# Vector-engine ordering of the expert-FFN hidden stage, and one helper for the first-step tests, in a software-pipelined decoder layer

A Trainium2 kernel in raw Bass, reviewed for correctness before it was run.

## The reference

~~~python
import numpy as np
import jax
import jax.numpy as jnp
def _softmax(x, axis=-1):
    return jax.nn.softmax(x, axis=axis)
def _gelu(x):
    return jax.nn.gelu(x, approximate=True)
def _silu(x):
    return jax.nn.silu(x)
def _sigmoid(x):
    return jax.nn.sigmoid(x)
def _layernorm(x, axis=-1, eps=1e-05):
    m = jnp.mean(x, axis=axis, keepdims=True)
    v = jnp.var(x, axis=axis, keepdims=True)
    return (x - m) / jnp.sqrt(v + eps)
def _scatter_add(tgt, idx, src, axis=0):
    return tgt.at[idx].add(src)
def _segment_sum(src, seg, n):
    return jax.ops.segment_sum(src, seg, n)
kernel_name = 'mk_decoder_postln_d1_seqx_r4_8b5b1a'
def setup_inputs(seed: int=0):
    np.random.seed(seed)
    _w = jnp.asarray
    def _rec_inputs():
        import jax
        import jax.numpy as jnp
        _rk = jax.random.key(seed)
        x = 7.22e-05 + 1 * jax.random.normal(jax.random.fold_in(_rk, 1), (16, 256, 256), jnp.float32)
        _lenS = 256 - jax.random.randint(jax.random.fold_in(_rk, 7), (16,), 0, max(1, 256 // 4) + 1, jnp.int32)
        _lenS2 = 256 - jax.random.randint(jax.random.fold_in(_rk, 8), (16,), 0, max(1, 256 // 4) + 1, jnp.int32)
        _ctx_768P = jax.random.normal(jax.random.fold_in(_rk, 11), (16, 16, 192), jnp.float32)
        _ctx_768c = jax.random.dirichlet(jax.random.fold_in(_rk, 511), 0.3 * jnp.ones((16,), jnp.float32), (16, 256))
        _ctx_768t = jnp.einsum('bsk,bkd->bsd', _ctx_768c, _ctx_768P)
        _ctx_768t = _ctx_768t * jax.lax.rsqrt(jnp.mean(jnp.square(_ctx_768t)) + 1e-12) * 0.953939
        ctx_768 = -0.000191848 + 0.999787 * (_ctx_768t + 0.3 * jax.random.normal(jax.random.fold_in(_rk, 611), (16, 256, 192), jnp.float32))
        return (x, ctx_768)
    x, ctx_768 = _rec_inputs()
    def _L0_attn_setup():
        import jax, jax.numpy as jnp
        import numpy as np
        L, B, D = (512, 8, 256)
        key = jax.random.key(seed)
        ks = jax.random.split(key, 10)
        s = 0.02
        return {'x': jax.random.normal(ks[0], (L, B, D), jnp.float32), 'mu_k': jax.random.uniform(ks[1], (D,), jnp.float32), 'mu_v': jax.random.uniform(ks[2], (D,), jnp.float32), 'mu_r': jax.random.uniform(ks[3], (D,), jnp.float32), 'Wk': jax.random.normal(ks[4], (D, D), jnp.float32) * s, 'Wv': jax.random.normal(ks[5], (D, D), jnp.float32) * s, 'Wr': jax.random.normal(ks[6], (D, D), jnp.float32) * s, 'W_out': jax.random.normal(ks[7], (D, D), jnp.float32) * s, 'w': jax.random.uniform(ks[8], (D,), jnp.float32), 'u': jax.random.uniform(ks[9], (D,), jnp.float32)}
    _L0_attn_all = _L0_attn_setup()
    _L0_attn_in = {k: v for k, v in _L0_attn_all.items() if k in ('mu_k', 'mu_v', 'mu_r', 'Wk', 'Wv', 'Wr', 'W_out', 'w', 'u')}
    del _L0_attn_all
    def _L0_xattn_setup():
        import jax, jax.numpy as jnp
        import numpy as np
        NUM_HEADS = 16
        CLAMP = 10000.0
        key = jax.random.key(seed)
        ks = jax.random.split(key, 8)
        B, Nq, Nkv, Cq, Ckv = (4, 512, 512, 256, 192)
        s_q = 1.0 / np.sqrt(Cq)
        s_kv = 1.0 / np.sqrt(Ckv)
        return {'query': jax.random.normal(ks[0], (B, Nq, Cq), jnp.float32), 'key_value': jax.random.normal(ks[1], (B, Nkv, Ckv), jnp.float32), 'Wq': jax.random.normal(ks[2], (Cq, Cq), jnp.float32) * s_q, 'bq': jnp.zeros((Cq,), jnp.float32), 'Wk': jax.random.normal(ks[3], (Ckv, Cq), jnp.float32) * s_kv, 'bk': jnp.zeros((Cq,), jnp.float32), 'Wv': jax.random.normal(ks[4], (Ckv, Cq), jnp.float32) * s_kv, 'bv': jnp.zeros((Cq,), jnp.float32), 'Wo': jax.random.normal(ks[5], (Cq, Cq), jnp.float32) * s_q, 'bo': jnp.zeros((Cq,), jnp.float32)}
    _L0_xattn_all = _L0_xattn_setup()
    _L0_xattn_in = {k: v for k, v in _L0_xattn_all.items() if k in ('Wq', 'bq', 'Wk', 'bk', 'Wv', 'bv', 'Wo', 'bo')}
    del _L0_xattn_all
    def _L0_ffn_setup():
        import jax, jax.numpy as jnp
        import numpy as np
        B, S, H = (2, 256, 256)
        E, F = (16, 128)
        G, TOPK_G, TOPK = (4, 2, 4)
        N_SHARED = 2
        ROUTE_SCALE = 1.0
        FS = N_SHARED * F
        def _gate(x, w_gate):
            T = x.shape[0]
            scores = jax.nn.sigmoid(x @ w_gate.T)
            sv = scores.reshape(T, G, E // G)
            group_scores = jax.lax.top_k(sv, 2)[0].sum(-1)
            top_groups = jax.lax.top_k(group_scores, TOPK_G)[1]
            allowed = jnp.zeros((T, G), dtype=bool).at[jnp.arange(T)[:, None], top_groups].set(True)
            masked = jnp.where(allowed[:, :, None], sv, -jnp.inf).reshape(T, E)
            _, idx = jax.lax.top_k(masked, TOPK)
            w = jnp.take_along_axis(scores, idx, axis=1)
            w = w / (w.sum(-1, keepdims=True) + 1e-06) * ROUTE_SCALE
            return (w, idx)
        def _swiglu(x, w1, w3, w2):
            return jax.nn.silu(x @ w1.T) * (x @ w3.T) @ w2.T
        key = jax.random.key(seed)
        ks = jax.random.split(key, 8)
        scale = 0.02
        return {'hidden_states': jax.random.normal(ks[0], (B, S, H), dtype=jnp.float32), 'w_gate': jax.random.normal(ks[1], (E, H), dtype=jnp.float32) * scale, 'w1_e': jax.random.normal(ks[2], (E, F, H), dtype=jnp.float32) * scale, 'w3_e': jax.random.normal(ks[3], (E, F, H), dtype=jnp.float32) * scale, 'w2_e': jax.random.normal(ks[4], (E, H, F), dtype=jnp.float32) * scale, 'w1_s': jax.random.normal(ks[5], (FS, H), dtype=jnp.float32) * scale, 'w3_s': jax.random.normal(ks[6], (FS, H), dtype=jnp.float32) * scale, 'w2_s': jax.random.normal(ks[7], (H, FS), dtype=jnp.float32) * scale}
    _L0_ffn_all = _L0_ffn_setup()
    _L0_ffn_in = {k: v for k, v in _L0_ffn_all.items() if k in ('w_gate', 'w1_e', 'w3_e', 'w2_e', 'w1_s', 'w3_s', 'w2_s')}
    del _L0_ffn_all
    return {'x': x, 'ctx_768': ctx_768, 'L0_attn_mu_k': _L0_attn_in['mu_k'], 'L0_attn_mu_v': _L0_attn_in['mu_v'], 'L0_attn_mu_r': _L0_attn_in['mu_r'], 'L0_attn_Wk': _L0_attn_in['Wk'], 'L0_attn_Wv': _L0_attn_in['Wv'], 'L0_attn_Wr': _L0_attn_in['Wr'], 'L0_attn_W_out': _L0_attn_in['W_out'], 'L0_attn_w': _L0_attn_in['w'], 'L0_attn_u': _L0_attn_in['u'], 'L0_xattn_Wq': _L0_xattn_in['Wq'], 'L0_xattn_bq': _L0_xattn_in['bq'], 'L0_xattn_Wk': _L0_xattn_in['Wk'], 'L0_xattn_bk': _L0_xattn_in['bk'], 'L0_xattn_Wv': _L0_xattn_in['Wv'], 'L0_xattn_bv': _L0_xattn_in['bv'], 'L0_xattn_Wo': _L0_xattn_in['Wo'], 'L0_xattn_bo': _L0_xattn_in['bo'], 'L0_ffn_w_gate': _L0_ffn_in['w_gate'], 'L0_ffn_w1_e': _L0_ffn_in['w1_e'], 'L0_ffn_w3_e': _L0_ffn_in['w3_e'], 'L0_ffn_w2_e': _L0_ffn_in['w2_e'], 'L0_ffn_w1_s': _L0_ffn_in['w1_s'], 'L0_ffn_w3_s': _L0_ffn_in['w3_s'], 'L0_ffn_w2_s': _L0_ffn_in['w2_s']}
def reference(x, ctx_768, L0_attn_mu_k, L0_attn_mu_v, L0_attn_mu_r, L0_attn_Wk, L0_attn_Wv, L0_attn_Wr, L0_attn_W_out, L0_attn_w, L0_attn_u, L0_xattn_Wq, L0_xattn_bq, L0_xattn_Wk, L0_xattn_bk, L0_xattn_Wv, L0_xattn_bv, L0_xattn_Wo, L0_xattn_bo, L0_ffn_w_gate, L0_ffn_w1_e, L0_ffn_w3_e, L0_ffn_w2_e, L0_ffn_w1_s, L0_ffn_w3_s, L0_ffn_w2_s):
    import jax
    import jax.numpy as jnp
    def _L0_attn_ref(x, mu_k, mu_v, mu_r, Wk, Wv, Wr, W_out, w, u):
        import jax, jax.numpy as jnp
        import numpy as np
        L, B, D = (512, 8, 256)
        Lx = x.shape[0]
        x_prev = jnp.concatenate([jnp.zeros_like(x[:1]), x[:-1]], axis=0)
        k = (mu_k * x + (1.0 - mu_k) * x_prev) @ Wk.T
        v = (mu_v * x + (1.0 - mu_v) * x_prev) @ Wv.T
        r = (mu_r * x + (1.0 - mu_r) * x_prev) @ Wr.T
        w_neg = -jnp.exp(w)
        exp_w = jnp.exp(w_neg)
        t = jnp.arange(Lx, dtype=x.dtype)
        ewp = jnp.exp(w_neg[None, :] * t[:, None])
        exp_k = jnp.exp(k)
        exp_k_v = exp_k * v
        n = 2 * Lx
        f_ewp = jnp.fft.rfft(ewp, n=n, axis=0)[:, None, :]
        f_ek = jnp.fft.rfft(exp_k, n=n, axis=0)
        f_ekv = jnp.fft.rfft(exp_k_v, n=n, axis=0)
        conv_ek = jnp.fft.irfft(f_ewp * f_ek, axis=0)[:Lx]
        conv_ekv = jnp.fft.irfft(f_ewp * f_ekv, axis=0)[:Lx]
        denominator = conv_ek
        numerator = conv_ekv
        exp_u = jnp.exp(u)
        denominator_out = (denominator - exp_k) / exp_w + exp_k * exp_u
        numerator_out = (numerator - exp_k_v) / exp_w + exp_k_v * exp_u
        return jax.nn.sigmoid(r) * numerator_out / denominator_out @ W_out.T
    def _L0_xattn_ref(query, key_value, Wq, bq, Wk, bk, Wv, bv, Wo, bo):
        import jax, jax.numpy as jnp
        import numpy as np
        NUM_HEADS = 16
        CLAMP = 10000.0
        B, Nq, Cq = query.shape
        Nkv = key_value.shape[1]
        H = NUM_HEADS
        D = Cq // H
        scale = D ** (-0.5)
        q = (query @ Wq + bq).reshape(B, Nq, H, D).transpose(0, 2, 1, 3)
        k = (key_value @ Wk + bk).reshape(B, Nkv, H, D).transpose(0, 2, 1, 3)
        v = (key_value @ Wv + bv).reshape(B, Nkv, H, D).transpose(0, 2, 1, 3)
        attn = jnp.einsum('bhqd,bhkd->bhqk', q, k) * scale
        attn = jnp.clip(attn, -CLAMP, CLAMP)
        attn = jax.nn.softmax(attn, axis=-1)
        attn = jnp.where(jnp.any(jnp.isnan(attn)), jnp.asarray(1.0 / Nkv, attn.dtype), attn)
        x = jnp.einsum('bhqk,bhkd->bqhd', attn, v).reshape(B, Nq, Cq)
        return x @ Wo + bo
    def _L0_ffn_ref(hidden_states, w_gate, w1_e, w3_e, w2_e, w1_s, w3_s, w2_s):
        import jax, jax.numpy as jnp
        import numpy as np
        B, S, H = (2, 256, 256)
        E, F = (16, 128)
        G, TOPK_G, TOPK = (4, 2, 4)
        N_SHARED = 2
        ROUTE_SCALE = 1.0
        FS = N_SHARED * F
        def _gate(x, w_gate):
            T = x.shape[0]
            scores = jax.nn.sigmoid(x @ w_gate.T)
            sv = scores.reshape(T, G, E // G)
            group_scores = jax.lax.top_k(sv, 2)[0].sum(-1)
            top_groups = jax.lax.top_k(group_scores, TOPK_G)[1]
            allowed = jnp.zeros((T, G), dtype=bool).at[jnp.arange(T)[:, None], top_groups].set(True)
            masked = jnp.where(allowed[:, :, None], sv, -jnp.inf).reshape(T, E)
            _, idx = jax.lax.top_k(masked, TOPK)
            w = jnp.take_along_axis(scores, idx, axis=1)
            w = w / (w.sum(-1, keepdims=True) + 1e-06) * ROUTE_SCALE
            return (w, idx)
        def _swiglu(x, w1, w3, w2):
            return jax.nn.silu(x @ w1.T) * (x @ w3.T) @ w2.T
        shape = hidden_states.shape
        x = hidden_states.reshape(-1, H)
        weights, idx = _gate(x, w_gate)
        combine = (jax.nn.one_hot(idx, E, dtype=x.dtype) * weights[..., None]).sum(1)
        g = jax.nn.silu(jnp.einsum('th,efh->tef', x, w1_e))
        u = jnp.einsum('th,efh->tef', x, w3_e)
        routed = jnp.einsum('tef,ehf,te->th', g * u, w2_e, combine)
        shared = _swiglu(x, w1_s, w3_s, w2_s)
        return (routed + shared).reshape(shape)
    x = _layernorm(x + _L0_attn_ref(x, L0_attn_mu_k, L0_attn_mu_v, L0_attn_mu_r, L0_attn_Wk, L0_attn_Wv, L0_attn_Wr, L0_attn_W_out, L0_attn_w, L0_attn_u), axis=-1)
    x = _layernorm(x + _L0_xattn_ref(x, ctx_768, L0_xattn_Wq, L0_xattn_bq, L0_xattn_Wk, L0_xattn_bk, L0_xattn_Wv, L0_xattn_bv, L0_xattn_Wo, L0_xattn_bo), axis=-1)
    x = _layernorm(x + _L0_ffn_ref(x, L0_ffn_w_gate, L0_ffn_w1_e, L0_ffn_w3_e, L0_ffn_w2_e, L0_ffn_w1_s, L0_ffn_w3_s, L0_ffn_w2_s), axis=-1)
    return x
_drawn_inputs = setup_inputs
def setup_inputs(seed=0):
    import zlib
    import numpy as np
    out = dict(_drawn_inputs(seed))
    spreads = {'L0_xattn_bq': (0.0, 0.1),
     'L0_xattn_bk': (0.0, 0.1),
     'L0_xattn_bv': (0.0, 0.1),
     'L0_xattn_bo': (0.0, 0.1)}
    factors = {}
    for name, (base, spread) in spreads.items():
        noise = np.random.default_rng([zlib.crc32(name.encode()), seed]).standard_normal(out[name].shape)
        drawn = base * np.exp(spread * noise) if base else spread * noise
        out[name] = jnp.asarray(drawn.astype(out[name].dtype))
    for name, factor in factors.items():
        out[name] = (out[name] * factor).astype(out[name].dtype)
    return out
~~~

## The kernel before

This version failed with a data race:

~~~text
RaceCondition: Single-core race (core 0)
WRITE(t1) without proper synchronization with prior op READ(t1) which is DVE instruction #2496, but this WRITE is only synchronized with DVE instructions through #2495.
Prior Instruction I-4289 : DVE TensorTensor wait:S[p_y]>=255 out=[dt.float32@hid_set:[[1024, 128], [1, 512]]] in=[dt.float32@t1_set:[[512, 128], [1, 512]], dt.float32@bU_set:[[512, 128], [1, 512]]] op=AluOpType.mult  update:S[d_h]++1
Current Instruction I-4291 : DVE TensorScalarPtr wait:S[a_tg]>=137 out=[dt.float32@t1_set:[[512, 128], [1, 512]]] in=[dt.float32@tg_set:[[512, 128], [1, 512]], 1, dt.float32@bG_set:[[512, 128], [1, 512]]] op0=AluOpType.add reverse0=False op1=AluOpType.mult reverse1=False apply_transpose=False is_tensor_scalar_addr=False is_scalar_tensor_tensor=True is_tensor_tensor_scan=False negate_second_output=False  update:S[d_t1]++1
~~~

~~~python
from contextlib import ExitStack
import numpy as np
import concourse.bass as bass
from concourse import mybir
F32 = mybir.dt.float32
ACT = mybir.ActivationFunctionType
ALU = mybir.AluOpType
AX = mybir.AxisListType
P = 128
L, TOK, D = 16, 256, 256
CKV = 192
CP = CKV // 2
NT = TOK // P
ND = D // P
HEADS, HD = 16, 16
HG = P // HD
E, F = 16, 128
GROUPS, TOPG, TOPK = 4, 2, 4
EG = E // GROUPS
PAIRS = E // 2 + 1
SCALE = float(HD) ** -0.5
CLAMP = 10000.0
EPS = 1e-5
VBLOCK = HG * (P + HD)
class Step:
    def __init__(self, i, off):
        self.i, self.off = i, off
        self.l = 2 * i + off
        self.half = i + off // 2
        self.par = off % 2
    def plus(self, k):
        return Step(self.i, self.off + k)
class Event:
    def __init__(self, sem, per):
        self.sem, self.per = sem, per
    def wait(self, eng, step, k=None):
        eng.wait_ge(self.sem, step.l * self.per + (self.per if k is None else k))
VECS = ["mu_k", "mu_v", "mu_r", "w", "u", "bq", "bk"]
def decoder_layer(nc, x, xT, ctxT, vecs, rows, wproj, wctx, w1, w3, w2, wg, ident, sel, parity, below, out):
    with ExitStack() as ctx:
        def sb(name, shape, dt=F32):
            return ctx.enter_context(nc.sbuf_tensor(name, shape, dt))
        def bank(name):
            return ctx.enter_context(nc.psum_tensor(name, [P, 512], F32))
        def sem(name):
            return ctx.enter_context(nc.semaphore(name))
        def event(name, per=1):
            return Event(sem(name), per)
        Wp = sb("Wp", [P, 6, ND, D])
        WK, WV, WR, WOUT, WQ, WO = range(6)
        Wc = sb("Wc", [CP, 2, 2, D])
        W1 = sb("W1", [P, ND, 2 * PAIRS * F])
        W3 = sb("W3", [P, ND, 2 * PAIRS * F])
        W2 = sb("W2", [P, 2 * PAIRS, D])
        Wg = sb("Wg", [P, ND, E])
        idn = sb("idn", [P, P])
        selh = sb("selh", [HEADS, ND, P])
        par_mask = sb("par_mask", [P, 2])
        lower = sb("lower", [P, E, E])
        vec = sb("vec", [P, len(VECS), ND])
        bv_row = sb("bv_row", [P, D])
        bo_row = sb("bo_row", [P, D])
        decay = sb("decay", [P, ND])
        ew = sb("ew", [P, ND])
        eu = sb("eu", [P, ND])
        qscale = sb("qscale", [P, 2])
        qbias = sb("qbias", [P, 2, ND])
        mhalf = sb("mhalf", [P, NT])
        xTs = sb("xTs", [P, 2, ND, TOK])
        xs = sb("xs", [P, 2, NT, D])
        cT = sb("cT", [CP, 2, 2, TOK])
        dx = sb("dx", [P, ND, TOK])
        mix = sb("mix", [P, 3, ND, TOK])
        ek = sb("ek", [P, ND, TOK])
        ekv = sb("ekv", [P, ND, TOK])
        thr = sb("thr", [P, ND, TOK])
        den = sb("den", [P, ND, TOK])
        num = sb("num", [P, ND, TOK])
        Sd = sb("Sd", [P, ND, TOK])
        Sn = sb("Sn", [P, ND, TOK])
        wkv = sb("wkv", [P, ND, TOK])
        z1 = sb("z1", [P, NT, D])
        x1 = sb("x1", [P, NT, D])
        x1T = sb("x1T", [P, ND, TOK])
        x1b = sb("x1b", [P, 2, NT, D])
        QT = sb("QT", [P, 2, 2, ND, TOK])
        KT = sb("KT", [P, 2, ND, TOK])
        Vs = sb("Vs", [P, NT, D])
        Vz = sb("Vz", [P, NT, ND * VBLOCK])
        Sc = sb("Sc", [P, 2, NT, TOK])
        nmx = sb("nmx", [P, HEADS, NT])
        Pr = sb("Pr", [P, 2, NT, TOK])
        rs = sb("rs", [P, NT, HEADS])
        rr = sb("rr", [P, NT, HEADS])
        PT = sb("PT", [P, 2, NT, TOK])
        rT = sb("rT", [HEADS, TOK])
        Rb = sb("Rb", [P, ND, TOK])
        aoT = sb("aoT", [P, ND, TOK])
        z2 = sb("z2", [P, NT, D])
        gth = sb("gth", [P, NT * E])
        sc = sb("sc", [P, NT, E])
        pair = sb("pair", [P, NT * GROUPS, 6])
        gsum = sb("gsum", [P, NT, GROUPS])
        ggt = sb("ggt", [P, NT, GROUPS, GROUPS])
        geq = sb("geq", [P, NT, GROUPS, GROUPS])
        grank = sb("grank", [P, NT, GROUPS])
        gok = sb("gok", [P, NT, GROUPS])
        msk = sb("msk", [P, NT, E])
        egt = sb("egt", [P, NT, E, E])
        eeq = sb("eeq", [P, NT, E, E])
        erank = sb("erank", [P, NT, E])
        wsel = sb("wsel", [P, NT, E])
        wsum = sb("wsum", [P, NT])
        wrec = sb("wrec", [P, NT])
        x2 = sb("x2", [P, 2, NT, D])
        x2T = sb("x2T", [P, 2, ND, TOK])
        comb = sb("comb", [P, 2, NT, E])
        tg = sb("tg", [P, 2, TOK])
        t1 = sb("t1", [P, 2, TOK])
        hid = sb("hid", [P, 2, 2, TOK])
        acc = sb("acc", [P, NT, D])
        yo = sb("yo", [P, 2, NT, D])
        st = sb("st", [P, 3, NT, 6])
        mv = sb("mv", [P, 3, NT, 2])
        vpe = sb("vpe", [P, 3, NT])
        rstd = sb("rstd", [P, 3, NT])
        bG, bU, bY0, bY1, bS, bT, bO, bM = (bank(n) for n in ("bG", "bU", "bY0", "bY1", "bS", "bT", "bO", "bM"))
        bY = [bY0, bY1]
        def cols(b, n=2):
            return b[:, :].rearrange("p (n c) -> p n c", n=n)
        s_att = sem("s_att")
        s_ffn = sem("s_ffn")
        s_const = sem("s_const")
        s_zero = sem("s_zero")
        s_ew = sem("s_ew")
        s_decay = sem("s_decay")
        s_qs = sem("s_qs")
        s_qb = sem("s_qb")
        s_in = [sem("s_in0"), sem("s_in1")]
        s_out = [sem("s_out0"), sem("s_out1")]
        d_dx = event("d_dx")
        d_mix = event("d_mix", 3)
        p_kvr = event("p_kvr", 3)
        a_ek = event("a_ek")
        d_ekv = event("d_ekv")
        a_thr = event("a_thr")
        d_den = event("d_den", 2)
        d_state = event("d_state", 2)
        d_wkv = event("d_wkv", 2)
        p_wout = event("p_wout")
        d_z1 = event("d_z1")
        d_x1 = event("d_x1")
        g_x1b = event("g_x1b")
        p_x1T = event("p_x1T")
        a_x1T = event("a_x1T")
        p_q = event("p_q")
        a_q = event("a_q")
        p_k = event("p_k")
        a_k = event("a_k")
        p_v = event("p_v")
        a_v = event("a_v")
        g_v = event("g_v")
        d_st = [event(f"d_st{n}") for n in range(3)]
        d_mv = [event(f"d_mv{n}") for n in range(3)]
        d_vpe = [event(f"d_vpe{n}") for n in range(3)]
        g_rstd = [event(f"g_rstd{n}") for n in range(3)]
        p_s = event("p_s", HEADS)
        d_clip = event("d_clip", HEADS)
        d_max = event("d_max", HEADS)
        a_exp = event("a_exp", HEADS)
        p_t = event("p_t", HEADS)
        a_pt = event("a_pt", HEADS)
        p_av = event("p_av", HEADS)
        d_rr = event("d_rr")
        p_rT = event("p_rT")
        a_rT = event("a_rT")
        p_R = event("p_R")
        a_R = event("a_R")
        d_ao = event("d_ao")
        p_wo = event("p_wo")
        d_z2 = event("d_z2")
        d_x2 = event("d_x2")
        p_x2T = event("p_x2T")
        a_x2T = event("a_x2T")
        p_gate = event("p_gate")
        a_gate = event("a_gate")
        d_gate = event("d_gate", 13)
        p_g = event("p_g", PAIRS)
        p_u = event("p_u", PAIRS)
        a_tg = event("a_tg", PAIRS)
        d_t1 = event("d_t1", PAIRS)
        d_h = event("d_h", PAIRS)
        p_y = event("p_y", 2 * PAIRS - 1)
        d_acc = event("d_acc", 2 * PAIRS - 1)
        d_yo = event("d_yo")
        block = ctx.enter_context(nc.Block())
        def bodies(eng, body):
            body(Step(0, -1), True, False, False)
            body(Step(0, 0), True, True, False)
            with eng.Fori(0, (L - 2) // 2) as i:
                body(Step(i, 1), True, True, True)
                body(Step(i, 2), True, True, True)
            body(Step(L // 2, -1), False, True, True)
            body(Step(L // 2, 0), False, False, True)
        @block.sync
        def _(sp):
            def load(step, first=False):
                p = step.par
                sp.dma_start(xTs[:, p], xT[bass.ds(step.l, 1)].rearrange("a (j p) t -> p (a j) t", p=P)).then_inc(s_in[p], 16)
                sp.dma_start(cT[:, p], ctxT[bass.ds(step.l, 1)].rearrange("a (j p) t -> p (a j) t", p=CP)).then_inc(s_in[p], 16)
                sp.dma_start(xs[:, p], x[bass.ds(step.l, 1)].rearrange("a (t p) d -> p (a t) d", p=P)).then_inc(s_in[p], 16)
            sp.dma_start(vec[:, :, :], vecs).then_inc(s_const, 16)
            sp.dma_start(par_mask[:, :], parity).then_inc(s_const, 16)
            load(Step(0, 0))
            sp.dma_start(Wp[:, :, :, :], wproj.rearrange("w (j p) d -> p w j d", p=P)).then_inc(s_att, 16)
            sp.dma_start(Wc[:, :, :, :], wctx.rearrange("w (j p) d -> p w j d", p=CP)).then_inc(s_att, 16)
            sp.dma_start(idn[:, :], ident).then_inc(s_const, 16)
            sp.dma_start(bv_row[:, :], rows[0]).then_inc(s_const, 16)
            sp.dma_start(bo_row[:, :], rows[1]).then_inc(s_const, 16)
            sp.dma_start(selh[:, :, :], sel).then_inc(s_const, 16)
            sp.dma_start(lower[:, :, :], below).then_inc(s_const, 16)
            sp.dma_start(Wg[:, :, :], wg.rearrange("(j p) e -> p j e", p=P)).then_inc(s_const, 16)
            sp.dma_start(W1[:, :, :], w1.rearrange("(j p) f -> p j f", p=P)).then_inc(s_ffn, 16)
            sp.dma_start(W3[:, :, :], w3.rearrange("(j p) f -> p j f", p=P)).then_inc(s_ffn, 16)
            sp.dma_start(W2[:, :, :], w2.rearrange("c p h -> p c h")).then_inc(s_ffn, 16)
            def body(s, A, B, C):
                a, c = s.plus(1), s.plus(-1)
                if A and not (isinstance(a.l, int) and a.l == L - 1):
                    d_mix.wait(sp, a)
                    load(a.plus(1))
                if C:
                    d_yo.wait(sp, c)
                    sp.dma_start(out[bass.ds(c.l, 1)].rearrange("a (t p) d -> p (a t) d", p=P), yo[:, c.par]).then_inc(s_out[c.par], 16)
            body(Step(0, -1), True, False, False)
            sp.wait_ge(s_zero, 1)
            body(Step(0, 0), True, True, False)
            with sp.Fori(0, (L - 4) // 2) as i:
                body(Step(i, 1), True, True, True)
                body(Step(i, 2), True, True, True)
            body(Step((L - 4) // 2, 1), True, True, True)
            body(Step((L - 4) // 2, 2), True, True, True)
            body(Step(L // 2, -1), False, True, True)
            body(Step(L // 2, 0), False, False, True)
            for p in range(2):
                sp.wait_ge(s_out[p], 16 * L // 2)
        @block.tensor
        def _(pe):
            mm = pe.matmul
            def proj(dst, w, src, n):
                for m in range(ND):
                    for j in range(n):
                        last = mm(dst[:, m, :], w[:, j, m * P:(m + 1) * P], src[:, j, :], start=(j == 0), stop=(j == n - 1))
                return last
            def token_proj(dst, w, src, n):
                for t in range(NT):
                    for j in range(n):
                        last = mm(dst[:, t, :], src[:, j, t * P:(t + 1) * P], w[:, j, :], start=(j == 0), stop=(j == n - 1))
                return last
            def turn(dst, src):
                for j in range(ND):
                    for t in range(NT):
                        last = pe.transpose(dst[:, j, t * P:(t + 1) * P], src[:, t, j * P:(j + 1) * P], idn[:, :])
                return last
            M = cols(bM)
            def a_chunk(s, n):
                if n == 0:
                    if s.i is 0 and s.off == 0:
                        pe.wait_ge(s_att, 32)
                    d_mix.wait(pe, s, 1)
                    proj(M, Wp[:, WK], mix[:, 0], ND).then_inc(p_kvr.sem, 1)
                elif n == 1:
                    d_mix.wait(pe, s, 2)
                    a_ek.wait(pe, s)
                    proj(M, Wp[:, WV], mix[:, 1], ND).then_inc(p_kvr.sem, 1)
                elif n == 2:
                    d_mix.wait(pe, s, 3)
                    d_ekv.wait(pe, s)
                    proj(M, Wp[:, WR], mix[:, 2], ND).then_inc(p_kvr.sem, 1)
                elif n == 3:
                    a_thr.wait(pe, s)
                    proj(M, Wc[:, 0], cT[:, s.par], 2).then_inc(p_k.sem, 1)
                elif n == 4:
                    a_k.wait(pe, s)
                    token_proj(M, Wc[:, 1], cT[:, s.par], 2).then_inc(p_v.sem, 1)
                elif n == 5:
                    a_v.wait(pe, s)
                    d_wkv.wait(pe, s)
                    token_proj(M, Wp[:, WOUT], wkv, ND).then_inc(p_wout.sem, 1)
                elif n == 6:
                    d_z1.wait(pe, s)
                    d_x1.wait(pe, s)
                    turn(M, x1).then_inc(p_x1T.sem, 1)
                elif n == 7:
                    a_x1T.wait(pe, s)
                    proj(M, Wp[:, WQ], x1T, ND).then_inc(p_q.sem, 1)
            def scores(s, h):
                g, m = divmod(h, HG)
                r = 32 * (m // 2)
                if h == 0:
                    a_q.wait(pe, s)
                    a_k.wait(pe, s)
                    a_v.wait(pe, s)
                    d_clip.wait(pe, s.plus(-1)) if not (s.i is 0 and s.off == 0) else None
                else:
                    d_clip.wait(pe, s, h)
                S = cols(bS)
                for t in range(NT):
                    last = mm(S[:, t, :], QT[r:r + 32, s.par, m % 2, g, t * P:(t + 1) * P], KT[r:r + 32, s.par, g, :], start=True, stop=True)
                last.then_inc(p_s.sem, 1)
            def turn_probs(s, h):
                a_exp.wait(pe, s, h + 1)
                if h:
                    a_pt.wait(pe, s, h)
                turn(cols(bT), Pr[:, h % 2]).then_inc(p_t.sem, 1)
            def values(s, h):
                g, m = divmod(h, HG)
                a_pt.wait(pe, s, h + 1)
                if h == 0:
                    g_v.wait(pe, s)
                if h == 0 and not (s.i is 0 and s.off == 0):
                    d_ao.wait(pe, s.plus(-1))
                O = cols(bO)
                c = g * VBLOCK + m * P
                for k in range(NT):
                    last = mm(O[:, g, :], Vz[:, k, c:c + P], PT[:, h % 2, k, :], start=(m == 0 and k == 0), stop=(m == HG - 1 and k == NT - 1))
                last.then_inc(p_av.sem, 1)
            def b_tail(s, n, a):
                if n == 0:
                    d_rr.wait(pe, s)
                    if a is not None:
                        a_q.wait(pe, a)
                    for t in range(NT):
                        last = pe.transpose(bM[0:HEADS, t * P:(t + 1) * P], rr[:, t, :], idn[:, :])
                    last.then_inc(p_rT.sem, 1)
                elif n == 1:
                    a_rT.wait(pe, s)
                    for g in range(ND):
                        last = mm(M[:, g, :], selh[:, g, :], rT[:, :], start=True, stop=True)
                    last.then_inc(p_R.sem, 1)
                elif n == 2:
                    d_ao.wait(pe, s)
                    token_proj(M, Wp[:, WO], aoT, ND).then_inc(p_wo.sem, 1)
                elif n == 3:
                    d_x2.wait(pe, s)
                    turn(M, x2[:, s.par]).then_inc(p_x2T.sem, 1)
                elif n == 4:
                    a_x2T.wait(pe, s)
                    for t in range(NT):
                        for j in range(ND):
                            last = mm(bM[:, t * E:(t + 1) * E], x2T[:, s.par, j, t * P:(t + 1) * P], Wg[:, j, :], start=(j == 0), stop=(j == ND - 1))
                    last.then_inc(p_gate.sem, 1)
            def gate_up(s, k, w, b, done, read):
                if k == 0:
                    a_x2T.wait(pe, s)
                    if not (s.i is 0 and s.off == 0):
                        read.wait(pe, s.plus(-1))
                else:
                    read.wait(pe, s, k)
                dst = cols(b)
                for i in range(2):
                    c = (2 * k + i) * F
                    for j in range(ND):
                        last = mm(dst[:, i, :], w[:, j, c:c + F], x2T[:, s.par, j, :], start=(j == 0), stop=(j == ND - 1))
                last.then_inc(done.sem, 1)
            def down(s, k, i):
                d_h.wait(pe, s, k + 1)
                if k == 0:
                    if not (s.i is 0 and s.off == 0):
                        d_acc.wait(pe, s.plus(-1))
                elif k == 1 and i == 0:
                    d_acc.wait(pe, s, 1)
                elif k > 1:
                    d_acc.wait(pe, s, 2 * (k - 1) + i)
                dst = cols(bY[i])
                for t in range(NT):
                    for c in ((0, 1) if k == 0 else (i,)):
                        last = mm(dst[:, t, :], hid[:, k % 2, c, t * P:(t + 1) * P], W2[:, 2 * k + c, :],
                                  start=(k > 0 or c == 0), stop=(k > 0 or c == 1))
                last.then_inc(p_y.sem, 1)
            def body(s, A, B, C):
                a, c = s.plus(1), s.plus(-1)
                for k in range(PAIRS + 1):
                    h = 2 * k
                    heads = B and h < HEADS
                    if heads:
                        scores(s, h)
                    if C and k < PAIRS:
                        gate_up(c, k, W1, bG, p_g, d_t1)
                    if B and 0 < h <= HEADS:
                        turn_probs(s, h - 1)
                    if C and k < PAIRS:
                        gate_up(c, k, W3, bU, p_u, d_h)
                    if B and 0 < h <= HEADS:
                        values(s, h - 1)
                    if heads:
                        scores(s, h + 1)
                    if C and k:
                        down(c, k - 1, 0)
                    if heads:
                        turn_probs(s, h)
                    if C and k > 1:
                        down(c, k - 1, 1)
                    if heads:
                        values(s, h)
                    if A and k < 8:
                        a_chunk(a, k)
                if B:
                    for n in range(5):
                        b_tail(s, n, a if A else None)
            pe.wait_ge(s_const, 16 * 8)
            pe.wait_ge(s_zero, 1)
            body(Step(0, -1), True, False, False)
            body(Step(0, 0), True, True, False)
            pe.wait_ge(s_ffn, 48)
            with pe.Fori(0, (L - 2) // 2) as i:
                body(Step(i, 1), True, True, True)
                body(Step(i, 2), True, True, True)
            body(Step(L // 2, -1), False, True, True)
            body(Step(L // 2, 0), False, False, True)
        @block.scalar
        def _(act):
            fn = act.activation
            M = bM[:, :]
            def flat(t):
                return t.rearrange("p a b -> p (a b)")
            act.wait_ge(s_const, 16 * 8)
            fn(ew[:, :], vec[:, 3, :], ACT.Exp).then_inc(s_ew, 1)
            fn(eu[:, :], vec[:, 4, :], ACT.Exp)
            act.wait_ge(s_ew, 1)
            fn(decay[:, :], ew[:, :], ACT.Exp, scale=-1.0).then_inc(s_decay, 1)
            act.wait_ge(s_qb, 1)
            def a_chunk(s, n):
                if n == 0:
                    p_kvr.wait(act, s, 1)
                    fn(flat(ek[:, :, :]), M, ACT.Exp).then_inc(a_ek.sem, 1)
                elif n == 2:
                    p_kvr.wait(act, s, 3)
                    fn(flat(thr[:, :, :]), M, ACT.Tanh, scale=0.5).then_inc(a_thr.sem, 1)
                elif n == 3:
                    p_k.wait(act, s)
                    for j in range(ND):
                        last = fn(KT[:, s.par, j, :], cols(bM)[:, j, :], ACT.Identity, bias=vec[:, 6, j:j + 1])
                    last.then_inc(a_k.sem, 1)
                elif n == 4:
                    p_v.wait(act, s)
                    if not (s.i is 0 and s.off == 0):
                        g_v.wait(act, s.plus(-1))
                    fn(flat(Vs[:, :, :]), M, ACT.Copy).then_inc(a_v.sem, 1)
                elif n == 6:
                    p_x1T.wait(act, s)
                    fn(flat(x1T[:, :, :]), M, ACT.Copy).then_inc(a_x1T.sem, 1)
                elif n == 7:
                    p_q.wait(act, s)
                    for hp in range(2):
                        for j in range(ND):
                            last = fn(QT[:, s.par, hp, j, :], cols(bM)[:, j, :], ACT.Identity,
                                      bias=qbias[:, hp, j:j + 1], scale=qscale[:, hp:hp + 1])
                    last.then_inc(a_q.sem, 1)
            def exps(s, h):
                d_max.wait(act, s, h + 1)
                if h >= 2:
                    p_t.wait(act, s, h - 1)
                for t in range(NT):
                    last = fn(Pr[:, h % 2, t, :], Sc[:, h % 2, t, :], ACT.Exp, bias=nmx[:, h, t:t + 1], accum_out=rs[:, t, h:h + 1])
                last.then_inc(a_exp.sem, 1)
            def copy_probs(s, h):
                p_t.wait(act, s, h + 1)
                if h >= 2:
                    p_av.wait(act, s, h - 1)
                fn(flat(PT[:, h % 2]), bT[:, :], ACT.Copy).then_inc(a_pt.sem, 1)
            def b_tail(s, n):
                if n == 0:
                    p_rT.wait(act, s)
                    fn(rT[:, :], bM[0:HEADS, 0:TOK], ACT.Copy).then_inc(a_rT.sem, 1)
                elif n == 1:
                    p_R.wait(act, s)
                    fn(flat(Rb[:, :, :]), M, ACT.Copy).then_inc(a_R.sem, 1)
                elif n == 3:
                    p_x2T.wait(act, s)
                    fn(flat(x2T[:, s.par]), M, ACT.Copy).then_inc(a_x2T.sem, 1)
                elif n == 4:
                    p_gate.wait(act, s)
                    fn(gth[:, :], bM[:, 0:NT * E], ACT.Tanh, scale=0.5).then_inc(a_gate.sem, 1)
            def body(s, A, B, C):
                a, c = s.plus(1), s.plus(-1)
                for k in range(PAIRS + 1):
                    h = 2 * k
                    heads = B and h < HEADS
                    if heads:
                        exps(s, h)
                    if C and k < PAIRS:
                        p_g.wait(act, c, k + 1)
                        fn(flat(tg[:, :, :]), bG[:, :], ACT.Tanh, scale=0.5).then_inc(a_tg.sem, 1)
                    if B and 0 < h <= HEADS:
                        copy_probs(s, h - 1)
                    if heads:
                        exps(s, h + 1)
                        copy_probs(s, h)
                    if A and k < 8:
                        a_chunk(a, k)
                if B:
                    for n in range(5):
                        b_tail(s, n)
            bodies(act, body)
        @block.vector
        def _(dve):
            stt, tt, ts = dve.scalar_tensor_tensor, dve.tensor_tensor, dve.tensor_scalar
            M = cols(bM)
            def flat(t):
                return t.rearrange("p a b -> p (a b)")
            def norm(n, s, src, dst, done):
                for t in range(NT):
                    last = dve.bn_stats(st[:, n, t, :], src[:, t, :])
                last.then_inc(d_st[n].sem, 1)
                dve.wait_ge(s_zero, 1)
                d_st[n].wait(dve, s)
                for t in range(NT):
                    last = dve.bn_aggr(mv[:, n, t, :], st[:, n, t, :])
                last.then_inc(d_mv[n].sem, 1)
                d_mv[n].wait(dve, s)
                ts(vpe[:, n, :], mv[:, n, :, 1], EPS, None, ALU.add).then_inc(d_vpe[n].sem, 1)
                g_rstd[n].wait(dve, s)
                for t in range(NT):
                    last = ts(dst[:, t, :], src[:, t, :], mv[:, n, t, 0:1], rstd[:, n, t:t + 1], ALU.subtract, ALU.mult)
                last.then_inc(done.sem, 1)
            dve.memset(xTs[:, 1], 0.0)
            dve.memset(Sd[:, :, :], 0.0)
            dve.memset(Sn[:, :, :], 0.0)
            dve.memset(mhalf[:, :], -0.5)
            dve.memset(Vz[:, :, :], 0.0).then_inc(s_zero, 1)
            dve.wait_ge(s_const, 16 * 8)
            ts(qscale[:, :], par_mask[:, :], SCALE, None, ALU.mult).then_inc(s_qs, 1)
            dve.wait_ge(s_zero, 1)
            dve.wait_ge(s_qs, 1)
            for hp in range(2):
                last = ts(qbias[:, hp, :], vec[:, 5, :], qscale[:, hp:hp + 1], None, ALU.mult)
            last.then_inc(s_qb, 1)
            dve.wait_ge(s_decay, 1)
            def a_chunk(s, n):
                if n == 0:
                    dve.wait_ge(s_in[s.par], 48 * (s.half + 1))
                    now, before = xTs[:, s.par], xTs[:, 1 - s.par]
                    tt(dx[:, :, :], now, before, ALU.subtract).then_inc(d_dx.sem, 1)
                    d_dx.wait(dve, s)
                    for m in range(3):
                        for j in range(ND):
                            last = stt(mix[:, m, j, :], dx[:, j, :], vec[:, m, j:j + 1], before[:, j, :], ALU.mult, ALU.add)
                        last.then_inc(d_mix.sem, 1)
                elif n == 1:
                    p_kvr.wait(dve, s, 2)
                    a_ek.wait(dve, s)
                    tt(ekv[:, :, :], ek[:, :, :], M, ALU.mult).then_inc(d_ekv.sem, 1)
                    for j in range(ND):
                        last = stt(den[:, j, :], ek[:, j, :], eu[:, j:j + 1], Sd[:, j, :], ALU.mult, ALU.add)
                    last.then_inc(d_den.sem, 1)
                    d_ekv.wait(dve, s)
                    for j in range(ND):
                        last = stt(num[:, j, :], ekv[:, j, :], eu[:, j:j + 1], Sn[:, j, :], ALU.mult, ALU.add)
                    last.then_inc(d_den.sem, 1)
                elif n == 2:
                    d_den.wait(dve, s)
                    for j in range(ND):
                        last = stt(Sd[:, j, :], Sd[:, j, :], decay[:, j:j + 1], ek[:, j, :], ALU.mult, ALU.add)
                    last.then_inc(d_state.sem, 1)
                    for j in range(ND):
                        last = stt(Sn[:, j, :], Sn[:, j, :], decay[:, j:j + 1], ekv[:, j, :], ALU.mult, ALU.add)
                    last.then_inc(d_state.sem, 1)
                elif n == 3:
                    a_thr.wait(dve, s)
                    dve.reciprocal(flat(den[:, :, :]), flat(den[:, :, :])).then_inc(d_wkv.sem, 1)
                    stt(flat(num[:, :, :]), flat(thr[:, :, :]), 1.0, flat(num[:, :, :]), ALU.add, ALU.mult).then_inc(d_num2.sem, 1)
                    d_wkv.wait(dve, s, 1)
                    d_num2.wait(dve, s)
                    tt(wkv[:, :, :], num[:, :, :], den[:, :, :], ALU.mult).then_inc(d_wkv.sem, 1)
                elif n == 5:
                    p_wout.wait(dve, s)
                    stt(z1[:, :, :], M, 0.5, xs[:, s.par], ALU.mult, ALU.add).then_inc(d_z1.sem, 1)
                    d_z1.wait(dve, s)
                    norm(0, s, z1, x1, d_x1)
            d_num2 = event("d_num2")
            def clip(s, h):
                p_s.wait(dve, s, h + 1)
                if h >= 2:
                    a_exp.wait(dve, s, h - 1)
                ts(flat(Sc[:, h % 2]), bS[:, :], CLAMP, -CLAMP, ALU.min, ALU.max).then_inc(d_clip.sem, 1)
                d_clip.wait(dve, s, h + 1)
                dve.tensor_reduce(nmx[:, h, :], Sc[:, h % 2], AX.X, ALU.max, negate=True).then_inc(d_max.sem, 1)
            def b_tail(s, n):
                if n == 0:
                    a_exp.wait(dve, s)
                    dve.reciprocal(flat(rr[:, :, :]), flat(rs[:, :, :])).then_inc(d_rr.sem, 1)
                elif n == 1:
                    a_R.wait(dve, s)
                    p_av.wait(dve, s)
                    tt(aoT[:, :, :], Rb[:, :, :], cols(bO), ALU.mult).then_inc(d_ao.sem, 1)
                elif n == 2:
                    p_wo.wait(dve, s)
                    g_x1b.wait(dve, s)
                    tt(z2[:, :, :], x1b[:, s.par], M, ALU.add).then_inc(d_z2.sem, 1)
                    d_z2.wait(dve, s)
                    norm(1, s, z2, x2[:, s.par], d_x2)
                elif n == 4:
                    a_gate.wait(dve, s)
                    router(s)
            def router(s):
                step = [0]
                def did(ins):
                    step[0] += 1
                    ins.then_inc(d_gate.sem, 1)
                    return step[0]
                def after(k):
                    d_gate.wait(dve, s, k)
                after(did(ts(flat(sc[:, :, :]), gth[:, :], 0.5, 0.5, ALU.mult, ALU.add)))
                v = sc[:, :, :].rearrange("p t (g e) -> p (t g) e", e=EG)
                for n, (i, j) in enumerate([(0, 1), (0, 2), (0, 3), (1, 2), (1, 3), (2, 3)]):
                    last = tt(pair[:, :, n:n + 1], v[:, :, i:i + 1], v[:, :, j:j + 1], ALU.add)
                after(did(last))
                after(did(dve.tensor_reduce(gsum[:, :, :].rearrange("p t g -> p (t g)"), pair[:, :, :], AX.X, ALU.max)))
                def ranks(val, gt, eq, rank, n):
                    for t in range(NT):
                        vj = val[:, t, :].rearrange("p (a e) -> p a e", a=1).to_broadcast([P, n, n])
                        vi = val[:, t, :].rearrange("p (e a) -> p e a", a=1).to_broadcast([P, n, n])
                        tt(gt[:, t], vj, vi, ALU.is_gt)
                        last = tt(eq[:, t], vj, vi, ALU.is_equal)
                    k = did(last)
                    after(k)
                    for t in range(NT):
                        last = tt(eq[:, t], eq[:, t], lower[:, 0:n, 0:n], ALU.mult)
                    after(did(last))
                    after(did(tt(gt.rearrange("p t i j -> p (t i j)"), gt.rearrange("p t i j -> p (t i j)"),
                                 eq.rearrange("p t i j -> p (t i j)"), ALU.add)))
                    after(did(dve.tensor_reduce(rank, gt.rearrange("p t i j -> p (t i) j"), AX.X, ALU.add)))
                ranks(gsum, ggt[:, :, :, :], geq[:, :, :, :], grank[:, :, :].rearrange("p t g -> p (t g)"), GROUPS)
                after(did(ts(gok[:, :, :], grank[:, :, :], float(TOPG) - 0.5, 2.0, ALU.is_lt, ALU.mult)))
                m4 = msk[:, :, :].rearrange("p t (g e) -> p (t g) e", e=EG)
                g4 = gok[:, :, :].rearrange("p t (g a) -> p (t g) a", a=1).to_broadcast([P, NT * GROUPS, EG])
                after(did(tt(m4, v, g4, ALU.mult)))
                ranks(msk, egt[:, :, :, :], eeq[:, :, :, :], erank[:, :, :].rearrange("p t e -> p (t e)"), E)
                for t in range(NT):
                    last = stt(wsel[:, t, :], erank[:, t, :], float(TOPK) - 0.5, sc[:, t, :], ALU.is_lt, ALU.mult,
                               accum_out=wsum[:, t:t + 1])
                last.then_inc(d_wsel.sem, 1)
                d_wsel.wait(dve, s)
                ts(wrec[:, :], wsum[:, :], 1e-6, 2.0, ALU.add, ALU.mult).then_inc(d_wsel2.sem, 1)
                d_wsel2.wait(dve, s)
                dve.reciprocal(wrec[:, :], wrec[:, :]).then_inc(d_wsel3.sem, 1)
                d_wsel3.wait(dve, s)
                for t in range(NT):
                    last = ts(comb[:, s.par, t, :], wsel[:, t, :], wrec[:, t:t + 1], None, ALU.mult)
                last.then_inc(d_comb.sem, 1)
                assert step[0] == d_gate.per, step[0]
            d_wsel, d_wsel2, d_wsel3, d_comb = (event(n) for n in ("d_wsel", "d_wsel2", "d_wsel3", "d_comb"))
            def hidden(s, k):
                a_tg.wait(dve, s, k + 1)
                stt(flat(t1[:, :, :]), flat(tg[:, :, :]), 1.0, bG[:, :], ALU.add, ALU.mult).then_inc(d_t1.sem, 1)
                d_t1.wait(dve, s, k + 1)
                p_u.wait(dve, s, k + 1)
                if k >= 2:
                    p_y.wait(dve, s, max(1, 2 * k - 3))
                elif not (s.i is 0 and s.off == 0):
                    p_y.wait(dve, s.plus(-1))
                tt(flat(hid[:, k % 2]), flat(t1[:, :, :]), bU[:, :], ALU.mult).then_inc(d_h.sem, 1)
            def gather(s, k, i):
                if k == 0:
                    p_y.wait(dve, s, 1)
                    if not (s.i is 0 and s.off == 0):
                        d_yo.wait(dve, s.plus(-1))
                    stt(acc[:, :, :], cols(bY0), 0.5, x2[:, s.par], ALU.mult, ALU.add).then_inc(d_acc.sem, 1)
                    return
                if k == 1 and i == 0:
                    d_comb.wait(dve, s)
                p_y.wait(dve, s, 2 * k + i)
                d_acc.wait(dve, s, 2 * k + i - 1)
                for t in range(NT):
                    e = 2 * (k - 1) + i
                    last = stt(acc[:, t, :], cols(bY[i])[:, t, :], comb[:, s.par, t, e:e + 1], acc[:, t, :], ALU.mult, ALU.add)
                last.then_inc(d_acc.sem, 1)
            def body(s, A, B, C):
                a, c = s.plus(1), s.plus(-1)
                for k in range(PAIRS + 1):
                    h = 2 * k
                    heads = B and h < HEADS
                    if heads:
                        clip(s, h)
                    if C and k < PAIRS:
                        hidden(c, k)
                    if heads:
                        clip(s, h + 1)
                    if C and k:
                        gather(c, k - 1, 0)
                        if k > 1:
                            gather(c, k - 1, 1)
                    if A and k < 8:
                        a_chunk(a, k)
                if B:
                    for n in range(4):
                        b_tail(s, n)
                if C:
                    d_acc.wait(dve, c)
                    if not (c.i is 0 and c.off in (0, 1)):
                        dve.wait_ge(s_out[c.par], 16 * c.half)
                    norm(2, c, acc, yo[:, c.par], d_yo)
                if B:
                    b_tail(s, 4)
            bodies(dve, body)
        @block.gpsimd
        def _(pool):
            def rsqrt(n, s):
                d_vpe[n].wait(pool, s)
                pool.tensor_tensor(rstd[:, n, :], vpe[:, n, :], mhalf[:, :], ALU.pow).then_inc(g_rstd[n].sem, 1)
            def body(s, A, B, C):
                a, c = s.plus(1), s.plus(-1)
                if A:
                    rsqrt(0, a)
                    d_x1.wait(pool, a)
                    for t in range(NT):
                        last = pool.tensor_tensor(x1b[:, a.par, t, :], x1[:, t, :], bo_row[:, :], ALU.add)
                    last.then_inc(g_x1b.sem, 1)
                if B:
                    rsqrt(1, s)
                if A:
                    a_v.wait(pool, a)
                    if B:
                        p_av.wait(pool, s)
                    for t in range(NT):
                        dst = Vz[:, t, :].rearrange("p (m c) -> p m c", c=P + HD)[:, :, 0:HD]
                        last = pool.tensor_tensor(dst, Vs[:, t, :].rearrange("p (m c) -> p m c", c=HD),
                                                  bv_row[:, :].rearrange("p (m c) -> p m c", c=HD), ALU.add)
                    last.then_inc(g_v.sem, 1)
                if C:
                    rsqrt(2, c)
            pool.wait_ge(s_zero, 1)
            pool.wait_ge(s_const, 16 * 8)
            bodies(pool, body)
def kernel(**inputs):
    import concourse.bacc as _bacc
    from concourse.bass_utils import run_bass_kernel_spmd as _run
    a = {k: np.asarray(v) for k, v in inputs.items()}
    at, xa, ff = "L0_attn_", "L0_xattn_", "L0_ffn_"
    def column(v):
        return v.reshape(ND, P).T
    p = np.arange(P)
    arrays = {
        "x": a["x"],
        "xT": a["x"].transpose(0, 2, 1),
        "ctxT": a["ctx_768"].transpose(0, 2, 1),
        "vecs": np.stack([column(a[at + "mu_k"]), column(a[at + "mu_v"]), column(a[at + "mu_r"]), column(a[at + "w"]),
                          column(a[at + "u"]), column(a[xa + "bq"]), column(a[xa + "bk"])], axis=1),
        "rows": np.stack([np.broadcast_to(a[xa + "bv"], (P, D)), np.broadcast_to(a[xa + "bo"], (P, D))]),
        "wproj": np.stack([a[at + "Wk"].T, a[at + "Wv"].T, a[at + "Wr"].T, a[at + "W_out"].T, a[xa + "Wq"], a[xa + "Wo"]]),
        "wctx": np.stack([a[xa + "Wk"], a[xa + "Wv"]]),
        "w1": np.concatenate([a[ff + "w1_s"], a[ff + "w1_e"].reshape(E * F, D)]).T,
        "w3": np.concatenate([a[ff + "w3_s"], a[ff + "w3_e"].reshape(E * F, D)]).T,
        "w2": np.concatenate([a[ff + "w2_s"].T.reshape(2, P, D), a[ff + "w2_e"].transpose(0, 2, 1)]),
        "wg": a[ff + "w_gate"].T,
        "ident": np.eye(P, dtype=np.float32),
        "sel": (np.arange(HEADS)[:, None, None] == HG * np.arange(ND)[None, :, None] + p[None, None, :] // HD).astype(np.float32),
        "parity": np.stack([p // HD % 2 == 0, p // HD % 2 == 1], axis=1).astype(np.float32),
        "below": np.ascontiguousarray(np.broadcast_to(np.tril(np.ones((E, E), np.float32), -1), (P, E, E))),
    }
    nc = _bacc.Bacc("TRN2", target_bir_lowering=False, num_devices=1)
    args = []
    for name, v in arrays.items():
        arrays[name] = v = np.ascontiguousarray(v)
        args.append(nc.dram_tensor(name, v.shape, mybir.dt.from_np(v.dtype), kind="ExternalInput").ap())
    out = nc.dram_tensor("out", (L, TOK, D), F32, kind="ExternalOutput").ap()
    decoder_layer(nc, *args, out)
    return _run(nc, [arrays], core_ids=[0]).results[0]["out"]
~~~

## The change

The race report showed the gate buffer `t1` being rewritten while an earlier Vector multiply that reads it was not known to be complete. The change makes each `hidden` call wait for the previous call's `d_h` increment, including the last call of the previous step. It also replaces the `s.i is 0 and s.off == 0` tests with a `first(step)` helper that compares the integer step number. Loop-carried steps keep their register-valued waits.

~~~diff
--- before.py
+++ after.py
@@ -34,8 +34,10 @@
     def __init__(self, sem, per):
         self.sem, self.per = sem, per
     def wait(self, eng, step, k=None):
         eng.wait_ge(self.sem, step.l * self.per + (self.per if k is None else k))
+def first(step):
+    return isinstance(step.l, int) and step.l == 0
 VECS = ["mu_k", "mu_v", "mu_r", "w", "u", "bq", "bk"]
 def decoder_layer(nc, x, xT, ctxT, vecs, rows, wproj, wctx, w1, w3, w2, wg, ident, sel, parity, below, out):
     with ExitStack() as ctx:
         def sb(name, shape, dt=F32):
@@ -263,9 +265,9 @@
                 return last
             M = cols(bM)
             def a_chunk(s, n):
                 if n == 0:
-                    if s.i is 0 and s.off == 0:
+                    if first(s):
                         pe.wait_ge(s_att, 32)
                     d_mix.wait(pe, s, 1)
                     proj(M, Wp[:, WK], mix[:, 0], ND).then_inc(p_kvr.sem, 1)
                 elif n == 1:
@@ -299,9 +301,9 @@
                 if h == 0:
                     a_q.wait(pe, s)
                     a_k.wait(pe, s)
                     a_v.wait(pe, s)
-                    d_clip.wait(pe, s.plus(-1)) if not (s.i is 0 and s.off == 0) else None
+                    d_clip.wait(pe, s.plus(-1)) if not first(s) else None
                 else:
                     d_clip.wait(pe, s, h)
                 S = cols(bS)
                 for t in range(NT):
@@ -316,9 +318,9 @@
                 g, m = divmod(h, HG)
                 a_pt.wait(pe, s, h + 1)
                 if h == 0:
                     g_v.wait(pe, s)
-                if h == 0 and not (s.i is 0 and s.off == 0):
+                if h == 0 and not first(s):
                     d_ao.wait(pe, s.plus(-1))
                 O = cols(bO)
                 c = g * VBLOCK + m * P
                 for k in range(NT):
@@ -351,9 +353,9 @@
                     last.then_inc(p_gate.sem, 1)
             def gate_up(s, k, w, b, done, read):
                 if k == 0:
                     a_x2T.wait(pe, s)
-                    if not (s.i is 0 and s.off == 0):
+                    if not first(s):
                         read.wait(pe, s.plus(-1))
                 else:
                     read.wait(pe, s, k)
                 dst = cols(b)
@@ -364,9 +366,9 @@
                 last.then_inc(done.sem, 1)
             def down(s, k, i):
                 d_h.wait(pe, s, k + 1)
                 if k == 0:
-                    if not (s.i is 0 and s.off == 0):
+                    if not first(s):
                         d_acc.wait(pe, s.plus(-1))
                 elif k == 1 and i == 0:
                     d_acc.wait(pe, s, 1)
                 elif k > 1:
@@ -442,9 +444,9 @@
                         last = fn(KT[:, s.par, j, :], cols(bM)[:, j, :], ACT.Identity, bias=vec[:, 6, j:j + 1])
                     last.then_inc(a_k.sem, 1)
                 elif n == 4:
                     p_v.wait(act, s)
-                    if not (s.i is 0 and s.off == 0):
+                    if not first(s):
                         g_v.wait(act, s.plus(-1))
                     fn(flat(Vs[:, :, :]), M, ACT.Copy).then_inc(a_v.sem, 1)
                 elif n == 6:
                     p_x1T.wait(act, s)
@@ -650,21 +652,25 @@
                 last.then_inc(d_comb.sem, 1)
                 assert step[0] == d_gate.per, step[0]
             d_wsel, d_wsel2, d_wsel3, d_comb = (event(n) for n in ("d_wsel", "d_wsel2", "d_wsel3", "d_comb"))
             def hidden(s, k):
+                if k:
+                    d_h.wait(dve, s, k)
+                elif not first(s):
+                    d_h.wait(dve, s.plus(-1))
                 a_tg.wait(dve, s, k + 1)
                 stt(flat(t1[:, :, :]), flat(tg[:, :, :]), 1.0, bG[:, :], ALU.add, ALU.mult).then_inc(d_t1.sem, 1)
                 d_t1.wait(dve, s, k + 1)
                 p_u.wait(dve, s, k + 1)
                 if k >= 2:
                     p_y.wait(dve, s, max(1, 2 * k - 3))
-                elif not (s.i is 0 and s.off == 0):
+                elif not first(s):
                     p_y.wait(dve, s.plus(-1))
                 tt(flat(hid[:, k % 2]), flat(t1[:, :, :]), bU[:, :], ALU.mult).then_inc(d_h.sem, 1)
             def gather(s, k, i):
                 if k == 0:
                     p_y.wait(dve, s, 1)
-                    if not (s.i is 0 and s.off == 0):
+                    if not first(s):
                         d_yo.wait(dve, s.plus(-1))
                     stt(acc[:, :, :], cols(bY0), 0.5, x2[:, s.par], ALU.mult, ALU.add).then_inc(d_acc.sem, 1)
                     return
                 if k == 1 and i == 0:
@@ -696,9 +702,9 @@
                     for n in range(4):
                         b_tail(s, n)
                 if C:
                     d_acc.wait(dve, c)
-                    if not (c.i is 0 and c.off in (0, 1)):
+                    if not (isinstance(c.l, int) and c.l < 2):
                         dve.wait_ge(s_out[c.par], 16 * c.half)
                     norm(2, c, acc, yo[:, c.par], d_yo)
                 if B:
                     b_tail(s, 4)
~~~

## The check

The check is the build for the chip, then a run in the instruction-level simulator with its race detector on. The run must end, and the outputs must be finite and agree with the reference within bounds. The ways it can end:

A. it passes
B. a data race: two accesses to the same memory (SBUF, PSUM or DRAM) that nothing orders, a PSUM bank conflict among them
C. a semaphore race: a wait that different increments can meet, or an increment or clear that is not ordered with a wait and can change what the wait sees
D. deadlock or hang: instructions wait on each other for ever, whether the build finds the cycle, the simulator stops, or the run times out
E. NaN or inf turns up in an output or on the way
F. wrong values: finite, but they differ from the reference by more than the check allows
G. a read of memory that was never written or still holds another tile's data, or an access out of bounds
H. the build refuses the kernel: no space, an operand or instruction that the hardware rules do not allow, or a check of the builder such as low-precision accumulation
I. the chip stops the program with an error

## The review, before the run

**Where the old run stopped.** `PAIRS` is 9, so `a_tg` counts 9 per step and `p_y` counts 17. `a_tg>=137` is 15·9+2 and `p_y>=255` is 14·17+17. The reported pair is therefore `hidden(l=15, k=0)` and `hidden(l=15, k=1)`, in the final `body(Step(L // 2, 0), False, False, True)`. Earlier bodies interleave `clip`, whose waits also ordered `t1`. This body has no heads. Everything DVE issued before it was accepted, so the FFN-only tail needs the closest reading.

**`t1`.** Writer and reader are both on DVE. The Trainium skill's "VectorE: DVE Perf Modes" says program order alone does not make same-engine dependencies safe. The new `d_h.wait(dve, s, k)` asks for 9l+k, which is exactly the multiply of call k-1. At k=0, `d_h.wait(dve, s.plus(-1))` asks for 9l, the previous step's last multiply. Both increments come from earlier DVE instructions, so neither wait can close a cycle. On the first loop trip the value is (0-1)·9+9 = 0.

**`hid`.** Call k overwrites slot k%2, last read by `down(k-2, 1)`, which is `p_y` number 2(k-2)+1 = 2k-3. That is the value waited for. Calls 0 and 1 wait for all 17 of the previous step. `down` waits for `d_h` k+1 before reading.

**`tg`, `bG`, `bU`.** PE rewrites `bG` after `d_t1` reaches k and `bU` after `d_h` reaches k. ACT rewrites `tg` after `p_g`, which follows that `d_t1`. DVE reads `bG` after `a_tg` and `bU` after `p_u`.

**`bY0`, `bY1`, `acc`.** `down(k,i)` is `p_y` number 2k+i, or 1 for k=0, and `gather` waits for the same number. For k>1 PE waits for `d_acc` 2(k-1)+i, the gather that last read that bank. `down(1,1)` has no own wait, but `down(0,0)` already waited for the whole previous step. Each gather with k>0 waits for `d_acc` 2k+i-1, its predecessor on `acc`. Totals are 17 on both sides.

**Final norm and store.** `d_acc.wait(dve, c)` asks for 272. For l=15, `c.half` is 7 and parity 1 has had seven stores, so `s_out` at 112 is right. The l=14 readers of `acc` and `mv` are closed by `d_yo.wait(dve, s.plus(-1))` in `gather(0)`; `st` is closed by `d_mv[2]`, and `vpe` by `g_rstd[2]`. SP stores after `d_yo` 16 and waits for 128 per parity, which is eight stores each.

**`comb` and `x2`.** `d_comb.wait(dve, s)` covers `comb`. The `x2` written by `norm(1)` returns to DVE through PE, ACT and `a_gate`.

**Helper.** `first` is true for `Step(0,0)` only; a register-valued `l` fails `isinstance`. The `c.l < 2` test is false for every C step, as the old test was. The `first` parameter of `load` only shadows it locally.

**Progress.** In trip k, PE needs `hidden(k-1)` and `gather(k-2,*)`, both from DVE trip k-1. DVE trip k needs gate-ups and `down(k-1,*)` from PE trip k. There is no cycle.

**Values.** The state recurrence gives the exclusive decayed sum plus `eu*ek`. The tanh form of sigmoid leaves a factor 2, removed by 0.5 in `z1`, by 0.5 in the shared gather, and by `(wsum+1e-6)*2`. `Vz` windows put head m at rows 16m of its output, and neighbouring heads fall outside. Masked `QT` selects one head of each 32-row pair. W1, W3 and W2 chunks 2k+i match expert 2(k-1)+i. Ranks break ties by lower index, like `top_k`. Accumulation groups sharing a bank run one after another, so a later `start` costs only bits, not finished data.

**Least trusted.** The router's `accum_out=wsum[:, t:t + 1]` is assumed to sum over the free dimension, and the output comparison was never reached before. Near-tie routing could also differ, but the 0.02-scale FFN weights keep that small.

A 0.87, B 0.04, C 0.01, D 0.01, E 0.01, F 0.04, G 0.01, H 0.005, I 0.005.

Forecast: A

## The result

The version passed the check.

## Why

**The reported pair.** `PAIRS` is 9, so `a_tg>=137` is 15·9+2, and `p_y>=255` is 14·17+17. The read of `t1` is the multiply of `hidden` at l=15, k=0. The write is the first instruction of `hidden` at l=15, k=1. The one wait in the code between the two, `a_tg>=137`, does not depend on that multiply. The tool says so: "this WRITE is only synchronized with DVE instructions through #2495". The Trainium skill's "VectorE: DVE Perf Modes" measures stale data for a same-engine read after a write with no semaphore; the reported pair is a write after a read, which that page does not measure.

**What closes it.** `d_h.wait(dve, s, k)` asks for 9l+k. At l=15, k=1 that is 136. Increment 136 is the one attached to the k=0 multiply. The wait stands before the `stt` that writes `t1`, so the read has finished when the write starts. The run before the change failed on this pair and the run after it passes, which decides this point.

**A second pair, by reading.** In the same body, k=1 ends with `gather(c, 0, 0)`, which waits only for `p_y` and `d_yo`. `hidden(15, 2)` then waited only for `a_tg` before its write. That increment depends on `gate_up(c, 2, W1)`, which PE issues before the W3 call that waits for `d_h` 2. Nothing there covered the k=1 multiply. From k=3 on, `gather(k-2, 1)` cases contain a `d_acc` wait for a DVE instruction issued after the previous multiply. The new wait covers every k alike. The old run stopped at the first pair, so this second exposure is not run.

**Earlier trips.** With heads present, `clip(s, h + 1)` follows `hidden(c, k)` and waits for its own `d_clip` increment, which DVE issues after the multiply. This explains why the report comes from the body `body(Step(L // 2, 0), False, False, True)`, the one body with FFN work and no heads.

**Counts and progress.** `d_h` gets one increment per call, 9 per step. At k=0 the wait `d_h.wait(dve, s.plus(-1))` asks for 9l, which is 0 at l=0 inside the loop. All awaited increments come from earlier DVE instructions. Asking for k+1 would have waited for the call's own multiply and hung. Asking for k-1 would have left the reported pair open. Putting the wait after the `stt` would also have left it open. These three slips are not run. The k=0 branch looks redundant, since `norm` and `router` wait on later DVE work in between; that too is not run.

**Buffers around it.** For k of 3 or more the `hid` slot k%2 was last read by `down(k-2, 1)`, which is `p_y` number 2k-3; at k=2 it was last read by `down(0, 0)`, number 1. Both are the value of `max(1, 2 * k - 3)`. PE rewrites `bG` after `d_t1` k and `bU` after `d_h` k.

**The helper.** `first(step)` is true for `Step(0, 0)` and false for loop steps, as the old test was. The test `isinstance(c.l, int) and c.l < 2` is never true for a step with C set, because the loop's `c.l` is a register value and the later ones are 14 and 15; the old form was never true there either. The helper therefore leaves every emitted wait as it was.

**Not settled.** The pass does not show the margin of the comparison, nor how close any router choice came to a tie.

## On a chip

Nothing shown ran on a chip. The Trainium skill's "ScalarE: Activation LUTs" measures `Exp` off by up to 165 ULP over [1,2). The kernel uses `Exp` upstream of the router, so an expert choice near a tie could come out otherwise there than in the reference. The waits themselves follow from the code and do not depend on timing.

## The review in hindsight

The review forecast A and was right. The deciding step was turning the report's numbers into trips: "`a_tg>=137` is 15·9+2" and 255 as 14·17+17 place both instructions in the final body, where no `clip` runs. From there it checked that 9l+k names exactly the multiply of call k-1, and that the wait cannot close a cycle because its increments come from earlier DVE work.

It also recomputed the neighbouring counts in that tail (`hid` against `p_y`, `acc` against `d_acc`, `s_out` at 112), which matters because the old run never got past the reported pair.

One gap is small but real. It checked the new wait for every k but did not name the other pair on `t1` that the old code left open. The pair from k=1 to k=2 in the same body was open as well, since `gather` returns early at k=0 without a `d_acc` wait. It made no difference here, because the new wait covers every k.

Its least trusted place, the sum in `accum_out=wsum[:, t:t + 1]`, did not stop the run.

## What to carry to other kernels

When a race report names semaphore values, divide them by the per-step counts to find the trip and the body. Then ask which wait protected the same pair in the other bodies. In a software pipeline, check each prologue and epilogue body separately, because a pair may be ordered in the steady state only by another stage's waits. For a scratch buffer written and read on one VectorE queue, put a wait that covers the last reader, such as one for its increment, or an explicit drain before the rewrite, in every trip.
